# A change to a kernel

A Trainium2 kernel in raw Bass. Each change is traced through the code before it is run; then its result is given, and at the end why.

## The inputs

The reference program's inputs, by name, type and shape:

~~~text
x: float32 [32, 256, 512]
adj: float32 [256, 256]
L0_gnn_wq: float32 [256]
L0_gnn_wk: float32 [256]
L0_gnn_bm: float32 [256]
L1_gnn_W_lang: float32 [512, 512]
L1_gnn_W_grav: float32 [512, 512]
L1_gnn_W_V: float32 [512, 512]
L1_gnn_W_O: float32 [512, 512]
L1_gnn_gate_logit: float32 []
L1_gnn_log_sigma: float32 []
L2_gnn_bias: float32 [512]
L3_gnn_W_lang: float32 [512, 512]
L3_gnn_W_grav: float32 [512, 512]
L3_gnn_W_V: float32 [512, 512]
L3_gnn_W_O: float32 [512, 512]
L3_gnn_gate_logit: float32 []
L3_gnn_log_sigma: float32 []
~~~

## The kernel

This version passes the check below. Parts that the changes do not touch are left out, as marked.

~~~python
from contextlib import ExitStack
import concourse.bass as bass
from concourse import mybir
from concourse.alu_op_type import AluOpType as ALU
F32 = mybir.dt.float32
F32R = mybir.dt.float32r
ACT = mybir.ActivationFunctionType
AX = mybir.AxisListType
P = 128
TILE_ORDER = (2, 1, 0, 3)
U = 512
EPS_LN = 1e-5
EPS_KERNEL = 1e-8
SLOPE = 0.01
DVE_LINKS = 18
def gnn_stack(nc, x, adj, wq, wk, bm, w1l, w1g, w1v, w1o, gate1, sigma1, bias2,
              w3l, w3g, w3v, w3o, gate3, sigma3, out):
    batches, nodes, feats = x.shape
    NT = nodes // P
    FT = feats // P
    TURNS = batches // 2
    x_tiles = x.rearrange("b (t p) n -> p (b t) n", p=P)
    out_tiles = out.rearrange("b (t p) n -> p (b t) n", p=P)
    ctx = ExitStack()
    with ctx:
        def sbuf(name, shape, dtype=F32):
            return ctx.enter_context(nc.sbuf_tensor(name, shape, dtype))
        def sem(name):
            return ctx.enter_context(nc.semaphore(name))
        def sems(name):
            return [sem(f"{name}{s}") for s in range(2)]
        ident = sbuf("ident", [P, P])
        ones = sbuf("ones", [P, 1])
# ... lines 34 to 48 left out
        full = [sbuf(f"full{s}", [P, 8, U]) for s in range(2)]
        X = [f[:, 0:2, :] for f in full]
        CUR = [f[:, 2:4, :] for f in full]
        M = [f[:, 4:8, :] for f in full]
        XS = [sbuf(f"xs{s}", [P, 4, U], F32R) for s in range(2)]
        ZS = [sbuf(f"zs{s}", [P, 8, U], F32R) for s in range(2)]
        VS = [sbuf(f"vs{s}", [P, 4, U], F32R) for s in range(2)]
# ... lines 56 to 73 left out
        rdeg = [sbuf(f"rdeg{s}", [P, 2, NT]) for s in range(2)]
        coef = [sbuf(f"coef{s}", [P, NT]) for s in range(2)]
        psum = [ctx.enter_context(nc.psum_tensor(f"psum{s}", [P, 4, U], F32)) for s in range(2)]
        XH = [t[:, 0:2, :] for t in XS]
        XL = [t[:, 2:4, :] for t in XS]
        def cut(t, a, b, width):
            return t[:, a:b, :].rearrange("p a (c w) -> p (a c) w", w=width)
        HTH = [cut(t, 0, 2, nodes) for t in XS]
        HTL = [cut(t, 2, 4, nodes) for t in XS]
        YTH = [cut(t, 2, 4, nodes) for t in ZS]
        YTL = [cut(t, 4, 6, nodes) for t in ZS]
        VH = [t[:, 0:2, :] for t in VS]
        VL = [t[:, 2:4, :] for t in VS]
        ATT = [[f[:, u, :] for u in (6, 7, 6, 5)] for f in full]
        ATH = [[t[:, u, :] for u in range(4)] for t in VS]
        ATL = [[t[:, u, :] for u in (0, 1, 6, 7)] for t in ZS]
        ZH = [[cut(t, 4 * k, 4 * k + 2, nodes) for k in range(2)] for t in ZS]
        ZL = [[cut(t, 4 * k + 2, 4 * k + 4, nodes) for k in range(2)] for t in ZS]
        KTH = [cut(t, 0, 1, nodes) for t in ZS]
        KTL = [cut(t, 1, 2, nodes) for t in ZS]
        def plain(ap):
            return ap.bitcast(F32)
        def halves(row):
            return row.rearrange("p (t m) -> p t m", m=nodes)
        def squares(row):
            return row.rearrange("p (t m) -> p t m", m=P)
        x_loaded = sems("x_loaded")
# ... lines 101 to 108 left out
        rows_ready = sems("rows_ready")
        cols_exp = sems("cols_exp")
        rows_exp = sems("rows_exp")
        btmp_ready = sems("btmp_ready")
        att_ready = sems("att_ready")
        ath_ready = sems("ath_ready")
        atl_ready = sems("atl_ready")
        att_sum = sems("att_sum")
# ... lines 117 to 123 left out
        res_ready = sems("res_ready")
# ... lines 125 to 151 left out
        kv_done = sems("kv_done")
# ... lines 153 to 182 left out
        def _(sp):
# ... lines 184 to 204 left out
            def load(s, j):
                sp.dma_start(X[s], x_tiles[:, bass.ds((j * 2 + s) * NT, NT), :]).then_inc(x_loaded[s], 16)
            def store(s, j):
                sp.wait_ge(cur_ready[s], j * 8 + 8)
                sp.dma_start(out_tiles[:, bass.ds((j * 2 + s) * NT, NT), :], CUR[s]).then_inc(stored[s], 16)
            sp.wait_ge(prep_pe, 32)
            load(0, 0)
            load(1, 0)
            with sp.Fori(0, TURNS - 1) as i:
                for s in range(2):
                    sp.wait_ge(res_ready[s], i * 8 + 2)
                    load(s, i + 1)
                store(0, i)
# ... lines 218 to 223 left out
        def _(pe):
            mm = nc.tensor.matmul
            def product(dst, terms, late=1, wait=None):
                early = [(a[0], a[2]) for a in terms] + [(a[1], a[2]) if late else (a[0], a[3]) for a in terms]
                last = [(a[0], a[3]) if late else (a[1], a[2]) for a in terms]
                for n, (a, b) in enumerate(early):
                    mm(dst, a, b, start=(n == 0), stop=False)
                if wait:
                    pe.wait_ge(*wait)
                for n, (a, b) in enumerate(last):
                    ins = mm(dst, a, b, start=False, stop=(n == len(last) - 1))
                return ins
            def flip(dst, src):
                return mm(dst, src, ident[:], is_transpose=True, start=True, stop=True)
            pe.wait_ge(ident_ready, 1)
            pe.wait_ge(adj_loaded, 16 * 5)
            for c in range(NT):
                for o in range(NT):
                    last = flip(psum[1][:, 3, c * nodes + o * P:c * nodes + (o + 1) * P],
                                adj_nat[:, o, c * P:(c + 1) * P])
            last.then_inc(adj_t_done, 1)
            for q, (kind, l, src) in enumerate(jobs):
                if q == 1:
                    pe.wait_ge(adj_prep, 1)
                for n in needs[q]:
                    pe.wait_ge(w_loaded[n], 16)
                if q >= 2:
                    pe.wait_ge(prep_out, 4 * (q - 1))
                if kind == "vo":
                    pe.wait_ge(prep_out, 4 * q)
                for t in range(FT):
                    dst = psum[q % 2][:, t, :]
                    for e in range(FT):
# ... lines 257 to 259 left out
                        else:
                            last = flip(dst[:, e * P:(e + 1) * P], src[:, e, t * P:(t + 1) * P])
                    last.then_inc(prep_pe, 1)
            def adj_x(s, j):
                pe.wait_ge(xh_ready[s], j + 1)
                pe.wait_ge(cos_ready[s], j * 2)
                for t in TILE_ORDER:
                    cols = slice(t * P, (t + 1) * P)
                    product(psum[s][:, t, 0:nodes + 2],
                            [(XH[s][:, c, cols], XL[s][:, c, cols], adj_rhs_hi[:, c, :], adj_rhs_lo[:, c, :])
                             for c in range(NT)],
                            late=0, wait=(xl_ready[s], j + 1) if t == TILE_ORDER[0] else None).then_inc(yt_done[s], 1)
            def k_rows(s, j):
                pe.wait_ge(kmat_ready[s], j + 1)
                for t in range(FT):
                    flip(psum[s][:, 2, t * P:(t + 1) * P], squares(M[s][:, 2, :])[:, t, :])
                flip(psum[s][:, 1, 0:P], M[s][:, 3, 0:P]).then_inc(kb_done[s], 1)
            def aggregate(s, j, tiles):
                if 0 in tiles:
                    pe.wait_ge(res_ready[s], j * 8)
                for t in tiles:
                    pe.wait_ge(ath_ready[s], j * 4 + (t + 1))
                    for o, bank in enumerate((3, 0)):
                        for y in (YTH, YTL):
                            mm(psum[s][:, bank, :], y[s][:, t, o * P:(o + 1) * P], ATH[s][t],
                               start=(t == 0 and y is YTH), stop=False)
                    pe.wait_ge(atl_ready[s], j * 4 + (t + 1))
                    for o, bank in enumerate((3, 0)):
                        last = mm(psum[s][:, bank, :], YTH[s][:, t, o * P:(o + 1) * P], ATL[s][t],
                                  start=False, stop=(t == FT - 1))
                        if t == FT - 1:
                            last.then_inc(agg_done[s], 1)
            def softmax_sums(s, j):
                pe.wait_ge(att_sum[s], j * 3 + 3)
                for t in range(FT):
                    last = mm(psum[s][:, 2, t:t + 1], ATT[s][3][:, t * P:(t + 1) * P], ones[:],
                              start=True, stop=True)
                last.then_inc(s_done[s], 1)
            def sum_rows(s, j):
                pe.wait_ge(smat_ready[s], j + 1)
                for t in range(FT):
                    last = flip(psum[s][:, 1, t * P:(t + 1) * P], squares(M[s][:, 3, :])[:, t, :])
                last.then_inc(rb_done[s], 1)
            def transpose_x(s, j, l):
                for n in range(NT):
                    pe.wait_ge(cur_ready[s], j * 8 + (4 * l + n + 1))
                    for d in range(FT):
                        c = (d % 2) * nodes + n * P
                        last = flip(psum[s][:, 1 + d // 2, c:c + P], CUR[s][:, n, d * P:(d + 1) * P])
                        if n == NT - 1 and d % 2:
                            last.then_inc(ht_done[s], 1)
            def project(s, j, l, kind, e):
                if kind == 0 and e == 0:
                    pe.wait_ge(hth_ready[s], j * 4 + (2 * l + 2))
                bank = (3, 0, 1, 2)[2 * kind + e // 2]
                wh, wl = w_hi[l]["lg"[kind]], w_lo[l]["lg"[kind]]
                cols = slice(e * P, (e + 1) * P)
                last = product(psum[s][:, bank, (e % 2) * nodes:(e % 2 + 1) * nodes],
                               [(wh[:, d, cols], wl[:, d, cols], HTH[s][:, d, :], HTL[s][:, d, :])
                                for d in range(FT)],
                               wait=(htl_ready[s], j * 4 + (2 * l + 2)) if kind == 0 and e == 0 else None)
                if e % 2:
                    last.then_inc(z_done[s], 1)
            def gram(s, j, l, kind, n):
                if n == 0:
                    pe.wait_ge(zl_ready[s], j * 8 + (4 * l + 2 * kind + 1))
                    pe.wait_ge(zh_ready[s], j * 8 + (4 * l + 2 * kind + 2))
                zh, zl = ZH[s][kind], ZL[s][kind]
                cols = slice(n * P, (n + 1) * P)
                hi = [(zh[:, e, cols], zh[:, e, :]) for e in range(FT)]
                lo = [p for e in range(FT) for p in ((zh[:, e, cols], zl[:, e, :]), (zl[:, e, cols], zh[:, e, :]))]
                for i, (a, b) in enumerate(hi + lo):
                    if n == 0 and i == len(hi):
                        pe.wait_ge(zl_ready[s], j * 8 + (4 * l + 2 * kind + 2))
                    last = mm(psum[s][:, (3, 1)[kind], n * nodes:(n + 1) * nodes], a, b,
                              start=(i == 0), stop=(i == 3 * FT - 1))
                if n == NT - 1:
                    last.then_inc(gram_done[s], 1)
            def values(s, j, l, n):
                cols = slice(n * P, (n + 1) * P)
                wh, wl = w_hi[l]["vo"], w_lo[l]["vo"]
                product(psum[s][:, 2 * n, :],
                        [(HTH[s][:, d, cols], HTL[s][:, d, cols], wh[:, d, :], wl[:, d, :])
                         for d in range(FT)]).then_inc(v_done[s], 1)
            def norm_rows(s, j, l):
                pe.wait_ge(mat_ready[s], j * 2 + (l + 1))
                pe.wait_ge(vl_ready[s], j * 4 + (2 * l + 1))
                for t in range(4):
                    last = flip(psum[s][:, 0, t * P:(t + 1) * P], squares(M[s][:, 2, :])[:, t, :])
                last.then_inc(bc_done[s], 1)
            def transpose_k(s, j, l, lo_next=None):
                pe.wait_ge(k_ready[s], j * 2 + (l + 1))
                if l == 1 and lo_next is not None:
                    pe.wait_ge(ytl_ready[s], lo_next * 4 + 4)
                for m in range(NT):
                    for n in range(NT):
                        last = flip(psum[s][:, 3, m * nodes + n * P:m * nodes + (n + 1) * P],
                                    halves(M[s][:, 0, :])[:, n, m * P:(m + 1) * P])
                last.then_inc(kt_done[s], 1)
            def mix_values(s, j, l, lo_next=None):
                pe.wait_ge(kth_ready[s], j * 2 + (l + 1))
                pe.wait_ge(vl_ready[s], j * 4 + (2 * l + 2))
                for n in range(NT):
                    if n == 1 and lo_next is not None:
                        pe.wait_ge(dq_ready[s], lo_next + 1)
                    cols = slice(n * P, (n + 1) * P)
                    product(psum[s][:, n, :],
                            [(KTH[s][:, m, cols], KTL[s][:, m, cols], VH[s][:, m, :], VL[s][:, m, :])
                             for m in range(NT)],
                            late=0, wait=(ktl_ready[s], j * 2 + (l + 1)) if n == 0 else None).then_inc(kv_done[s], 1)
            def layer2(s, j):
                pe.wait_ge(x2h_ready[s], j * 2 + 2)
                for m in range(NT):
                    cols = slice(m * P, (m + 1) * P)
                    product(psum[s][:, 2 + m, :],
                            [(w2_hi[:, n, cols], w2_lo[:, n, cols], XH[s][:, n, :], XL[s][:, n, :])
                             for n in range(NT)],
                            wait=(x2l_ready[s], j * 2 + 2) if m == 0 else None).then_inc(l2_done[s], 1)
            def first_layer(s, j):
                adj_x(s, j)
                k_rows(s, j)
                aggregate(s, j, (0, 1, 2, 3))
                softmax_sums(s, j)
                sum_rows(s, j)
                transpose_x(s, j, 0)
# ... lines 385 to 401 left out
            def seam_slot(s, js, l, r, jr, jn):
                if jr is not None:
                    norm_rows(r, jr, 1)
                for e in range(3):
                    project(s, js, l, 0, e)
                if jn is not None:
                    adj_x(r, jn)
                project(s, js, l, 0, 3)
                project(s, js, l, 1, 0)
                if jn is not None:
                    k_rows(r, jn)
                if jr is not None:
                    transpose_k(r, jr, 1, jn)
                project(s, js, l, 1, 1)
                if jr is not None:
                    mix_values(r, jr, 1, jn)
                project(s, js, l, 1, 2)
                project(s, js, l, 1, 3)
                if jn is not None:
                    aggregate(r, jn, (0, 1))
                gram(s, js, l, 0, 0)
                if jn is not None:
                    aggregate(r, jn, (2, 3))
                gram(s, js, l, 0, 1)
                if jn is not None:
                    softmax_sums(r, jn)
                gram(s, js, l, 1, 0)
                if jn is not None:
                    sum_rows(r, jn)
                gram(s, js, l, 1, 1)
                values(s, js, l, 0)
                values(s, js, l, 1)
                if jn is not None:
                    transpose_x(r, jn, 0)
            def tail(r, j):
                norm_rows(r, j, 1)
                transpose_k(r, j, 1)
                mix_values(r, j, 1)
            first_layer(0, 0)
            seam_slot(0, 0, 0, 1, None, 0)
            with pe.Fori(0, TURNS - 1) as i:
                middle_slot(1, i, 0, 0, i)
                middle_slot(0, i, 1, 1, i)
                seam_slot(1, i, 1, 0, i, i + 1)
# ... lines 446 to 452 left out
        def _(act):
            def run(dst, src, func=ACT.Copy, **kw):
                return nc.scalar.activation(dst, src, func, **kw)
            act.wait_ge(small_loaded, 16 * 7)
            for l in range(2):
                run(gate_tmp[:, l, 0:1], gate_in[:, l, 0:1], ACT.Exp, scale=-1.0).then_inc(gate_exp, 1)
                run(inv_s2[l][:], gate_in[:, l, 1:2], ACT.Exp, scale=-2.0).then_inc(gate_exp, 1)
            for q, (kind, l, _) in enumerate(jobs):
                if kind == "o":
                    continue
                for t in range(FT):
                    act.wait_ge(prep_pe, 4 * q + t + 1)
                    run(w_hi[l][kind][:, t, :], psum[q % 2][:, t, :]).then_inc(prep_hi, 1)
            def split_x(s, j):
                act.wait_ge(x_loaded[s], j * 16 + 16)
                act.wait_ge(v_done[s], j * 4)
                run(XH[s], X[s]).then_inc(xh_ready[s], 1)
            def split_adj_x(s, j):
                for n, t in enumerate(TILE_ORDER):
                    act.wait_ge(yt_done[s], j * 4 + (n + 1))
                    run(YTH[s][:, t, :], psum[s][:, t, 0:nodes]).then_inc(yth_ready[s], 1)
            def softmax_columns(s, j):
                act.wait_ge(dq_ready[s], j + 1)
                run(a_col[s][:], dq[s][:], ACT.Exp)
                run(b_col[s][:], dq[s][:], ACT.Exp, scale=SLOPE).then_inc(cols_exp[s], 1)
            def softmax_rows(s, j):
                act.wait_ge(rows_ready[s], j * 2 + 1)
                run(M[s][:, 1, :], M[s][:, 1, :], ACT.Exp, scale=SLOPE - 1.0).then_inc(rows_exp[s], 1)
                act.wait_ge(rows_ready[s], j * 2 + 2)
                run(M[s][:, 0, :], M[s][:, 0, :], ACT.Exp, scale=1.0 - SLOPE).then_inc(rows_exp[s], 1)
            def low_slope(s, j, t):
                if t == 0:
                    act.wait_ge(cols_exp[s], j + 1)
                    act.wait_ge(rows_exp[s], j * 2 + 1)
                if t == 2:
                    act.wait_ge(att_sum[s], j * 3 + 1)
                run(ATT[s][t], M[s][:, 1, :], scale=b_col[s][:, t:t + 1]).then_inc(btmp_ready[s], 1)
            def split_att(s, j, t):
                if t == 0:
                    act.wait_ge(kv_done[s], j * 4)
                act.wait_ge(att_ready[s], j * 4 + (t + 1))
                run(ATH[s][t], ATT[s][t]).then_inc(ath_ready[s], 1)
            def sum_row(s, j):
                act.wait_ge(rb_done[s], j + 1)
                run(M[s][:, 0, :], psum[s][:, 1, :]).then_inc(rrow_ready[s], 1)
            def relu_rows(s, j):
                for o in range(NT):
                    act.wait_ge(scaled_ready[s], j * 2 + (o + 1))
                    run(M[s][:, 1 + o, :], M[s][:, 1 + o, :], ACT.Relu,
                        bias=bm_col[:, o:o + 1]).then_inc(relu_ready[s], 1)
            def split_xt(s, j, l):
                for h in range(2):
                    act.wait_ge(ht_done[s], j * 4 + (2 * l + h + 1))
                    run(XH[s][:, h, :], psum[s][:, 1 + h, :]).then_inc(hth_ready[s], 1)
            def split_z(s, j, l, kind, part):
                act.wait_ge(z_done[s], j * 8 + (4 * l + 2 * kind + part + 1))
                run(ZS[s][:, 4 * kind + part, :],
                    psum[s][:, (3, 0, 1, 2)[2 * kind + part], :]).then_inc(zh_ready[s], 1)
            def split_v(s, j, l, n):
                act.wait_ge(v_done[s], j * 4 + (2 * l + n + 1))
                run(VH[s][:, n, :], psum[s][:, 2 * n, :]).then_inc(vh_ready[s], 1)
            def sq_row(s, j, l):
                act.wait_ge(bc_done[s], j * 2 + (l + 1))
                run(M[s][:, 3, 0:nodes], psum[s][:, 0, nodes:2 * nodes]).then_inc(sqrow_ready[s], 1)
            def gauss(s, j, l):
                act.wait_ge(dist_ready[s], j * 2 + (l + 1))
                m = halves(M[s][:, 1, :])
                for n in range(NT):
                    last = run(m[:, n, :], m[:, n, :], ACT.Exp, scale=inv_s2[l][:], bias=gbias[s][:, n:n + 1])
                last.then_inc(gauss_ready[s], 1)
            def split_kt(s, j, l):
                act.wait_ge(kt_done[s], j * 2 + (l + 1))
                run(ZS[s][:, 0, :], psum[s][:, 3, :]).then_inc(kth_ready[s], 1)
            def split_x2(s, j):
                for n in range(NT):
                    act.wait_ge(cur_ready[s], j * 8 + (2 + n + 1))
                    run(XH[s][:, n, :], CUR[s][:, n, :]).then_inc(x2h_ready[s], 1)
            def attention(s, j, t):
                low_slope(s, j, t)
                low_slope(s, j, t + 1)
                split_att(s, j, t)
                split_att(s, j, t + 1)
            def first_layer(s, j):
                split_x(s, j)
                split_adj_x(s, j)
                softmax_columns(s, j)
                softmax_rows(s, j)
                attention(s, j, 0)
                attention(s, j, 2)
                sum_row(s, j)
                relu_rows(s, j)
                split_xt(s, j, 0)
            def middle_slot(s, js, l, r, jr):
                sq_row(r, jr, 0)
                gauss(r, jr, 0)
                split_z(s, js, l, 0, 0)
                split_z(s, js, l, 0, 1)
                split_kt(r, jr, 0)
                split_z(s, js, l, 1, 0)
                split_x2(r, jr)
                split_z(s, js, l, 1, 1)
                split_v(s, js, l, 0)
                split_xt(r, jr, 1)
                split_v(s, js, l, 1)
            def seam_slot(s, js, l, r, jr, jn):
                if jr is not None:
                    sq_row(r, jr, 1)
                if jn is not None:
                    split_x(r, jn)
                if jr is not None:
                    gauss(r, jr, 1)
                split_z(s, js, l, 0, 0)
                if jn is not None:
                    split_adj_x(r, jn)
                split_z(s, js, l, 0, 1)
                if jn is not None:
                    softmax_columns(r, jn)
                if jr is not None:
                    split_kt(r, jr, 1)
                if jn is not None:
                    softmax_rows(r, jn)
                split_z(s, js, l, 1, 0)
                if jn is not None:
                    attention(r, jn, 0)
                    attention(r, jn, 2)
                split_z(s, js, l, 1, 1)
                if jn is not None:
                    sum_row(r, jn)
                    relu_rows(r, jn)
                split_v(s, js, l, 0)
                split_v(s, js, l, 1)
                if jn is not None:
                    split_xt(r, jn, 0)
            def tail(r, j):
                sq_row(r, j, 1)
                gauss(r, j, 1)
                split_kt(r, j, 1)
            first_layer(0, 0)
            seam_slot(0, 0, 0, 1, None, 0)
            with act.Fori(0, TURNS - 1) as i:
                middle_slot(1, i, 0, 0, i)
                middle_slot(0, i, 1, 1, i)
                seam_slot(1, i, 1, 0, i, i + 1)
# ... lines 596 to 602 left out
        def _(dve):
# ... lines 604 to 607 left out
            def own(s, j, ins):
                links[s] += 1
                ins.then_inc(dve_link[s], 1)
                dve.wait_ge(dve_link[s], j * DVE_LINKS + links[s])
            def low(dst, src, hi):
                return tt(dst, src, plain(hi), ALU.subtract)
            prep = [0]
            def link(ins):
                prep[0] += 1
                ins.then_inc(prep_link, 1)
                dve.wait_ge(prep_link, prep[0])
# ... lines 619 to 652 left out
            def norm_stats(s, j, layer):
                for n in range(NT):
                    dve.wait_ge(res_ready[s], j * 8 + (2 * layer + n + 1))
                    ins = nc.vector.bn_stats(stats[s][:, n, :], CUR[s][:, n, :])
                ins.then_inc(stats_ready[s], 1)
                dve.wait_ge(stats_ready[s], j * 4 + (layer + 1))
                nc.vector.tensor_copy(count[s][:], stats[s][:, 0, 0:1])
                for n in range(NT):
                    ins = nc.vector.bn_aggr(mv[s][:, n, :], stats[s][:, n, :])
                ins.then_inc(mean_ready[s], 1)
                dve.wait_ge(mean_ready[s], j * 4 + (layer + 1))
                ts(veps[s][:], mv[s][:, :, 1], EPS_LN, None, ALU.add).then_inc(var_ready[s], 1)
            def normalise(s, j, layer):
                dve.wait_ge(rstd_ready[s], j * 4 + (layer + 1))
                for n in range(NT):
                    ins = ts(CUR[s][:, n, :], CUR[s][:, n, :], mv[s][:, n, 0:1], rstd[s][:, n:n + 1],
                             ALU.subtract, ALU.mult)
                    ins.then_inc(cur_ready[s], 1)
            def split_adj_x(s, j):
                def lo(n):
                    t = TILE_ORDER[n]
                    dve.wait_ge(yth_ready[s], j * 4 + (n + 1))
                    low(YTL[s][:, t, :], psum[s][:, t, 0:nodes], YTH[s][:, t, :]).then_inc(ytl_ready[s], 1)
                lo(0)
                lo(1)
                dve.wait_ge(yth_ready[s], j * 4 + 4)
                own(s, j, nc.vector.tensor_copy(qk[s][:], psum[s][:, :, nodes:nodes + 2]))
                own(s, j, nc.vector.reduce_max(qmax_col[s][:], qk[s][:, :, 0], AX.X))
                nc.vector.tensor_copy(squares(M[s][:, 2, :]), qk[s][:, :, 1:2].to_broadcast([P, FT, P]))
                nc.vector.tensor_copy(M[s][:, 3, 0:P],
                                      qmax_col[s][:].to_broadcast([P, P])).then_inc(kmat_ready[s], 1)
                lo(2)
                lo(3)
            def softmax_args(s, j):
                dve.wait_ge(kb_done[s], j + 1)
                own(s, j, nc.vector.reduce_max(qmax[s][:], psum[s][:, 1, 0:P], AX.X))
                ts(dq[s][:], qk[s][:, :, 0], qmax[s][:], None, ALU.subtract).then_inc(dq_ready[s], 1)
                ts(M[s][:, 1, :], psum[s][:, 2, :], qmax[s][:], 0.0, ALU.add,
                   ALU.max).then_inc(rows_ready[s], 1)
            def softmax_row(s, j):
                ts(M[s][:, 0, :], psum[s][:, 2, :], qmax[s][:], 0.0, ALU.add,
                   ALU.min).then_inc(rows_ready[s], 1)
            def attention(s, j, t):
                dve.wait_ge(rows_exp[s], j * 2 + 2)
                dve.wait_ge(btmp_ready[s], j * 4 + (t + 1))
                stt(ATT[s][t], M[s][:, 0, :], a_col[s][:, t:t + 1], ATT[s][t],
                    ALU.mult, ALU.max).then_inc(att_ready[s], 1)
            def split_att(s, j, t):
                dve.wait_ge(ath_ready[s], j * 4 + (t + 1))
                low(ATL[s][t], ATT[s][t], ATH[s][t]).then_inc(atl_ready[s], 1)
            def sum_squares(s, j):
                dve.wait_ge(s_done[s], j + 1)
                own(s, j, nc.vector.reciprocal(rsum[s][:], psum[s][:, 2, 0:FT]))
                nc.vector.tensor_copy(squares(M[s][:, 3, :]),
                                      rsum[s][:].unsqueeze(2).to_broadcast([P, FT, P])).then_inc(smat_ready[s], 1)
            def scale_agg(s, j):
                dve.wait_ge(rrow_ready[s], j + 1)
                for o, bank in enumerate((3, 0)):
                    dve.wait_ge(agg_done[s], j * 2 + (o + 1))
                    tt(M[s][:, 1 + o, :], psum[s][:, bank, :], M[s][:, 0, :],
                       ALU.mult).then_inc(scaled_ready[s], 1)
            def add_x(s, j):
                dve.wait_ge(stored[s], j * 16)
                for o in range(NT):
                    dve.wait_ge(relu_ready[s], j * 2 + (o + 1))
                    ins = tt(CUR[s][:, o, :], M[s][:, 1 + o, :], X[s][:, o, :], ALU.add)
                    ins.then_inc(res_ready[s], 1)
            def split_xt(s, j, l):
                for h in range(2):
                    dve.wait_ge(hth_ready[s], j * 4 + (2 * l + h + 1))
                    low(XL[s][:, h, :], psum[s][:, 1 + h, :], XH[s][:, h, :]).then_inc(htl_ready[s], 1)
            def split_z(s, j, l, kind, part):
                dve.wait_ge(zh_ready[s], j * 8 + (4 * l + 2 * kind + part + 1))
                low(ZS[s][:, 4 * kind + 2 + part, :], psum[s][:, (3, 0, 1, 2)[2 * kind + part], :],
                    ZS[s][:, 4 * kind + part, :]).then_inc(zl_ready[s], 1)
            def split_v(s, j, l, n):
                dve.wait_ge(vh_ready[s], j * 4 + (2 * l + n + 1))
                low(VL[s][:, n, :], psum[s][:, 2 * n, :], VH[s][:, n, :]).then_inc(vl_ready[s], 1)
            def cosine_start(s, j, l):
                dve.wait_ge(gram_done[s], j * 4 + (2 * l + 1))
                for n in range(NT):
                    nc.vector.tensor_tensor_reduce(
                        squares(M[s][:, 2, :])[:, n, :], psum[s][:, 3, n * (nodes + P):n * (nodes + P) + P], ident[:],
                        1.0, 0.0, ALU.mult, ALU.add, diag[s][:, 0, n:n + 1])
                own(s, j, stt(halves(M[s][:, 0, :]), halves(psum[s][:, 3, :]), 0.0, adj_off[:],
                              ALU.max, ALU.mult))
                ts(sq_l[s][:], diag[s][:, 0, :], EPS_KERNEL ** 2, None, ALU.max)
            def gauss_start(s, j, l):
                dve.wait_ge(gram_done[s], j * 4 + (2 * l + 2))
                for n in range(NT):
                    ins = nc.vector.tensor_tensor_reduce(
                        squares(M[s][:, 2, :])[:, 2 + n, :], psum[s][:, 1, n * (nodes + P):n * (nodes + P) + P], ident[:],
                        1.0, 0.0, ALU.mult, ALU.add, diag[s][:, 1, n:n + 1])
                own(s, j, ins)
                own(s, j, ts(rnq[s][:, 1, :], diag[s][:, 1, :], -0.5, None, ALU.mult))
                ts(gbias[s][:], rnq[s][:, 1, :], inv_s2[l][:], None, ALU.mult).then_inc(sq_ready[s], 1)
            def norm_squares(s, j, l):
                dve.wait_ge(rn_ready[s], j * 2 + (l + 1))
                nc.vector.tensor_copy(
                    squares(M[s][:, 2, :]),
                    rnq[s][:].rearrange("p a b -> p (a b)").unsqueeze(2).to_broadcast([P, 4, P])
                ).then_inc(mat_ready[s], 1)
            def kernel_rows(s, j, l):
                dve.wait_ge(sqrow_ready[s], j * 2 + (l + 1))
                tt(halves(M[s][:, 1, :]), halves(psum[s][:, 1, :]),
                   M[s][:, 3:4, 0:nodes].to_broadcast([P, NT, nodes]), ALU.add).then_inc(dist_ready[s], 1)
                m = halves(M[s][:, 0, :])
                for n in range(NT):
                    ins = stt(m[:, n, :], psum[s][:, 0, 0:nodes], rnq[s][:, 0, n:n + 1], m[:, n, :],
                              ALU.mult, ALU.mult, accum_out=deg[s][:, 0, n:n + 1])
                ins.then_inc(cos_ready[s], 1)
            def kernel_mix(s, j, l):
                dve.wait_ge(gauss_ready[s], j * 2 + (l + 1))
                dve.wait_ge(cos_ready[s], j * 2 + (l + 1))
                m, g = halves(M[s][:, 0, :]), halves(M[s][:, 1, :])
                for n in range(NT):
                    ins = stt(g[:, n, :], g[:, n, :], 1.0, adj_off[:, n, :], ALU.min, ALU.mult,
                              accum_out=deg[s][:, 1, n:n + 1])
                own(s, j, ins)
                ts(degm[s][:], deg[s][:], EPS_KERNEL, None, ALU.max)
                own(s, j, ts(g, g, mix[l][:, 1:2], None, ALU.mult))
                own(s, j, nc.vector.reciprocal(rdeg[s][:], degm[s][:]))
                own(s, j, stt(coef[s][:], rdeg[s][:, 0, :], mix[l][:, 0:1], degm[s][:, 1, :],
                              ALU.mult, ALU.mult))
                for n in range(NT):
                    ins = stt(m[:, n, :], m[:, n, :], coef[s][:, n:n + 1], g[:, n, :], ALU.mult, ALU.add)
                ins.then_inc(k_ready[s], 1)
            def split_kt(s, j, l):
                dve.wait_ge(kth_ready[s], j * 2 + (l + 1))
                low(ZS[s][:, 1, :], psum[s][:, 3, :], ZS[s][:, 0, :]).then_inc(ktl_ready[s], 1)
            def add_kv(s, j, l):
                for n in range(NT):
                    dve.wait_ge(kv_done[s], j * 4 + (2 * l + n + 1))
                    stt(CUR[s][:, n, :], psum[s][:, n, :], rdeg[s][:, 1, n:n + 1], CUR[s][:, n, :],
                        ALU.mult, ALU.add).then_inc(res_ready[s], 1)
            def split_x2(s, j):
                for n in range(NT):
                    dve.wait_ge(x2h_ready[s], j * 2 + (n + 1))
                    low(XL[s][:, n, :], CUR[s][:, n, :], XH[s][:, n, :]).then_inc(x2l_ready[s], 1)
            def add_bias2(s, j):
                for m in range(NT):
                    dve.wait_ge(l2_done[s], j * 2 + (m + 1))
                    tt(CUR[s][:, m, :], psum[s][:, 2 + m, :], bias2_row[:], ALU.add).then_inc(res_ready[s], 1)
            def first_layer(s, j):
                split_adj_x(s, j)
                softmax_args(s, j)
                softmax_row(s, j)
                for t in range(FT):
                    attention(s, j, t)
                    split_att(s, j, t)
                sum_squares(s, j)
                scale_agg(s, j)
                add_x(s, j)
                norm_stats(s, j, 0)
                normalise(s, j, 0)
                split_xt(s, j, 0)
            def middle_slot(s, js, l, r, jr):
                kernel_rows(r, jr, 0)
                kernel_mix(r, jr, 0)
                split_z(s, js, l, 0, 0)
                split_z(s, js, l, 0, 1)
                split_kt(r, jr, 0)
                add_kv(r, jr, 0)
                norm_stats(r, jr, 1)
                split_z(s, js, l, 1, 0)
                normalise(r, jr, 1)
                split_x2(r, jr)
                split_z(s, js, l, 1, 1)
                cosine_start(s, js, l)
                add_bias2(r, jr)
                norm_stats(r, jr, 2)
                normalise(r, jr, 2)
# ... lines 825 to 829 left out
            def seam_slot(s, js, l, r, jr, jn):
                if jr is not None:
                    kernel_rows(r, jr, 1)
                    kernel_mix(r, jr, 1)
                split_z(s, js, l, 0, 0)
                if jn is not None:
                    end_batch_links(r)
                    split_adj_x(r, jn)
                split_z(s, js, l, 0, 1)
                if jn is not None:
                    softmax_args(r, jn)
                if jr is not None:
                    split_kt(r, jr, 1)
                if jn is not None:
                    softmax_row(r, jn)
                split_z(s, js, l, 1, 0)
                if jn is not None:
                    attention(r, jn, 0)
                    attention(r, jn, 1)
                if jr is not None:
                    add_kv(r, jr, 1)
                if jn is not None:
                    for t in range(2):
                        split_att(r, jn, t)
                    for t in range(2, 4):
                        attention(r, jn, t)
                split_z(s, js, l, 1, 1)
                if jn is not None:
                    for t in range(2, 4):
                        split_att(r, jn, t)
                if jr is not None:
                    norm_stats(r, jr, 3)
                    normalise(r, jr, 3)
                cosine_start(s, js, l)
                if jn is not None:
                    sum_squares(r, jn)
                    scale_agg(r, jn)
                    add_x(r, jn)
                    norm_stats(r, jn, 0)
                gauss_start(s, js, l)
                split_v(s, js, l, 0)
                if jn is not None:
                    normalise(r, jn, 0)
                norm_squares(s, js, l)
                split_v(s, js, l, 1)
                if jn is not None:
                    split_xt(r, jn, 0)
            def end_batch_links(s):
                assert links[s] in (0, DVE_LINKS), links
                links[s] = 0
            def tail(r, j):
                kernel_rows(r, j, 1)
                kernel_mix(r, j, 1)
                split_kt(r, j, 1)
                add_kv(r, j, 1)
                norm_stats(r, j, 3)
                normalise(r, j, 3)
            first_layer(0, 0)
            seam_slot(0, 0, 0, 1, None, 0)
            with dve.Fori(0, TURNS - 1) as i:
                middle_slot(1, i, 0, 0, i)
                middle_slot(0, i, 1, 1, i)
                seam_slot(1, i, 1, 0, i, i + 1)
                seam_slot(0, i + 1, 0, 1, i, i + 1)
# ... lines 894 to 898 left out
        @block.gpsimd
        def _(pool):
            nc.gpsimd.memset(ident[:], 0.0).then_inc(zeros_ready, 1)
            pool.wait_ge(zeros_ready, 1)
            nc.gpsimd.affine_select(out=ident[:], in_=ident[:], compare_op=ALU.not_equal, fill=1.0, base=0,
                                    pattern=[[-1, P]], channel_multiplier=1).then_inc(ident_ready, 1)
            def split_x(s, j):
                pool.wait_ge(xh_ready[s], j + 1)
                nc.gpsimd.tensor_tensor(XL[s], X[s], plain(XH[s]), ALU.subtract).then_inc(xl_ready[s], 1)
            def add_att(s, j, tiles):
                for t in tiles:
                    pool.wait_ge(atl_ready[s], j * 4 + (t + 1))
                    if t > 1:
                        pool.wait_ge(att_sum[s], j * 3 + (t - 1))
                    nc.gpsimd.tensor_tensor(ATT[s][t], ATT[s][t - 1], ATT[s][t], ALU.add).then_inc(att_sum[s], 1)
            def inverse_std(s, j, layer):
                pool.wait_ge(var_ready[s], j * 4 + (layer + 1))
                nc.gpsimd.tensor_tensor(rstd[s][:], veps[s][:], minus_half[:], ALU.pow).then_inc(rstd_ready[s], 1)
            def inverse_norm(s, j, l):
                pool.wait_ge(sq_ready[s], j * 2 + (l + 1))
                nc.gpsimd.tensor_tensor(rnq[s][:, 0, :], sq_l[s][:], minus_half[:],
                                        ALU.pow).then_inc(rn_ready[s], 1)
            def middle_slot(s, js, l, r, jr):
                inverse_std(r, jr, 1)
                inverse_std(r, jr, 2)
                inverse_norm(s, js, l)
            def seam_slot(s, js, l, r, jr, jn):
                if jn is not None:
                    split_x(r, jn)
                if jn is not None:
                    add_att(r, jn, (1, 2))
                if jr is not None:
                    inverse_std(r, jr, 3)
                if jn is not None:
                    add_att(r, jn, (3,))
                    inverse_std(r, jn, 0)
                inverse_norm(s, js, l)
            split_x(0, 0)
            add_att(0, 0, (1, 2, 3))
            inverse_std(0, 0, 0)
            seam_slot(0, 0, 0, 1, None, 0)
            with pool.Fori(0, TURNS - 1) as i:
                middle_slot(1, i, 0, 0, i)
                middle_slot(0, i, 1, 1, i)
                seam_slot(1, i, 1, 0, i, i + 1)
                seam_slot(0, i + 1, 0, 1, i, i + 1)
            e = TURNS - 1
            middle_slot(1, e, 0, 0, e)
# ... lines 947 to 949 left out
_INS = ["x", "adj", "L0_gnn_wq", "L0_gnn_wk", "L0_gnn_bm",
# ... lines 951 to 953 left out
_OUTS = [((32, 256, 512), "float32")]
def kernel(**inputs):
# ... lines 956 to 961 left out
    for name in _INS:
# ... lines 963 to 966 left out
        args.append(nc.dram_tensor(f"in_{name}_dram", a.shape, _mybir.dt.from_np(a.dtype), kind="ExternalInput").ap())
    for i, (shape, dtype) in enumerate(_OUTS):
        dt = _mybir.dt.from_np(_np.dtype(dtype))
        args.append(nc.dram_tensor(f"out_{i}_dram", shape, dt, kind="ExternalOutput").ap())
# ... lines 971 to 974 left out
~~~

## The check

Each version is built for the chip and then run in the instruction-level simulator with its race detector on. The run must end, and the outputs must be finite and agree with the reference within bounds. A version can fail by a data race, a semaphore race, a deadlock, NaN or inf, wrong values, a read of memory that it has not written, or a refusal by the build. The simulator fills memory that was never written with NaN and refuses most reads of bytes that still belong to an earlier tile. The race detector takes semaphore waits and drains, with what follows from them, as order. Queue order serves between TensorE's matmuls and transposes, except in the row-tile case below; on another engine it does not order a compute instruction's write after an earlier compute instruction's read, whatever the distance. It also counts as data races, when nothing orders them, two engines on one PSUM bank and 32-partition quadrant, reads included; two matmuls from different row tiles of one tiling mode into one bank and quadrant; and two Pool instructions in which different Q7 cores both read or both write the same 16 partitions, the cores being counted from each operand's start partition. A wait on an engine's compute instruction covers its earlier compute instructions. Most reads of SBUF or PSUM bytes last written under another tensor's name are refused, padding included.

## Change 1, to the kernel above

~~~diff
--- before.py
+++ after.py
@@ -84,7 +84,7 @@
         YTL = [cut(t, 4, 6, nodes) for t in ZS]
         VH = [t[:, 0:2, :] for t in VS]
         VL = [t[:, 2:4, :] for t in VS]
-        ATT = [[f[:, u, :] for u in (6, 7, 6, 5)] for f in full]
+        ATT = [[f[:, u, :] for u in (6, 7, 7, 5)] for f in full]
         ATH = [[t[:, u, :] for u in range(4)] for t in VS]
         ATL = [[t[:, u, :] for u in (0, 1, 6, 7)] for t in ZS]
         ZH = [[cut(t, 4 * k, 4 * k + 2, nodes) for k in range(2)] for t in ZS]
@@ -274,9 +274,9 @@
                 for t in range(FT):
                     flip(psum[s][:, 2, t * P:(t + 1) * P], squares(M[s][:, 2, :])[:, t, :])
                 flip(psum[s][:, 1, 0:P], M[s][:, 3, 0:P]).then_inc(kb_done[s], 1)
-            def aggregate(s, j, tiles):
-                if 0 in tiles:
-                    pe.wait_ge(res_ready[s], j * 8)
+            def aggregate(s, j, tiles, jp=None):
+                if jp is not None:
+                    pe.wait_ge(res_ready[s], jp * 8 + 7)
                 for t in tiles:
                     pe.wait_ge(ath_ready[s], j * 4 + (t + 1))
                     for o, bank in enumerate((3, 0)):
@@ -292,7 +292,7 @@
             def softmax_sums(s, j):
                 pe.wait_ge(att_sum[s], j * 3 + 3)
                 for t in range(FT):
-                    last = mm(psum[s][:, 2, t:t + 1], ATT[s][3][:, t * P:(t + 1) * P], ones[:],
+                    last = mm(psum[s][:, 2, t:t + 1], ATT[s][0][:, t * P:(t + 1) * P], ones[:],
                               start=True, stop=True)
                 last.then_inc(s_done[s], 1)
             def sum_rows(s, j):
@@ -418,21 +418,19 @@
                 project(s, js, l, 1, 2)
                 project(s, js, l, 1, 3)
                 if jn is not None:
-                    aggregate(r, jn, (0, 1))
+                    aggregate(r, jn, (0, 1), jr)
                 gram(s, js, l, 0, 0)
                 if jn is not None:
+                    softmax_sums(r, jn)
                     aggregate(r, jn, (2, 3))
+                    sum_rows(r, jn)
                 gram(s, js, l, 0, 1)
-                if jn is not None:
-                    softmax_sums(r, jn)
                 gram(s, js, l, 1, 0)
-                if jn is not None:
-                    sum_rows(r, jn)
                 gram(s, js, l, 1, 1)
                 values(s, js, l, 0)
+                if jn is not None:
+                    transpose_x(r, jn, 0)
                 values(s, js, l, 1)
-                if jn is not None:
-                    transpose_x(r, jn, 0)
             def tail(r, j):
                 norm_rows(r, j, 1)
                 transpose_k(r, j, 1)
@@ -475,17 +473,17 @@
                 act.wait_ge(dq_ready[s], j + 1)
                 run(a_col[s][:], dq[s][:], ACT.Exp)
                 run(b_col[s][:], dq[s][:], ACT.Exp, scale=SLOPE).then_inc(cols_exp[s], 1)
-            def softmax_rows(s, j):
-                act.wait_ge(rows_ready[s], j * 2 + 1)
-                run(M[s][:, 1, :], M[s][:, 1, :], ACT.Exp, scale=SLOPE - 1.0).then_inc(rows_exp[s], 1)
-                act.wait_ge(rows_ready[s], j * 2 + 2)
-                run(M[s][:, 0, :], M[s][:, 0, :], ACT.Exp, scale=1.0 - SLOPE).then_inc(rows_exp[s], 1)
+            def softmax_row(s, j, row):
+                act.wait_ge(rows_ready[s], j * 2 + (row + 1))
+                run(M[s][:, 1 - row, :], M[s][:, 1 - row, :], ACT.Exp,
+                    scale=(SLOPE - 1.0, 1.0 - SLOPE)[row]).then_inc(rows_exp[s], 1)
             def low_slope(s, j, t):
                 if t == 0:
                     act.wait_ge(cols_exp[s], j + 1)
                     act.wait_ge(rows_exp[s], j * 2 + 1)
                 if t == 2:
                     act.wait_ge(att_sum[s], j * 3 + 1)
+                    act.wait_ge(atl_ready[s], j * 4 + 2)
                 run(ATT[s][t], M[s][:, 1, :], scale=b_col[s][:, t:t + 1]).then_inc(btmp_ready[s], 1)
             def split_att(s, j, t):
                 if t == 0:
@@ -527,18 +525,22 @@
                 for n in range(NT):
                     act.wait_ge(cur_ready[s], j * 8 + (2 + n + 1))
                     run(XH[s][:, n, :], CUR[s][:, n, :]).then_inc(x2h_ready[s], 1)
-            def attention(s, j, t):
-                low_slope(s, j, t)
-                low_slope(s, j, t + 1)
-                split_att(s, j, t)
-                split_att(s, j, t + 1)
+            def attention(s, j):
+                softmax_row(s, j, 0)
+                low_slope(s, j, 0)
+                softmax_row(s, j, 1)
+                low_slope(s, j, 1)
+                split_att(s, j, 0)
+                split_att(s, j, 1)
+                low_slope(s, j, 2)
+                low_slope(s, j, 3)
+                split_att(s, j, 2)
+                split_att(s, j, 3)
             def first_layer(s, j):
                 split_x(s, j)
                 split_adj_x(s, j)
                 softmax_columns(s, j)
-                softmax_rows(s, j)
-                attention(s, j, 0)
-                attention(s, j, 2)
+                attention(s, j)
                 sum_row(s, j)
                 relu_rows(s, j)
                 split_xt(s, j, 0)
@@ -570,19 +572,16 @@
                 if jr is not None:
                     split_kt(r, jr, 1)
                 if jn is not None:
-                    softmax_rows(r, jn)
+                    attention(r, jn)
                 split_z(s, js, l, 1, 0)
-                if jn is not None:
-                    attention(r, jn, 0)
-                    attention(r, jn, 2)
                 split_z(s, js, l, 1, 1)
                 if jn is not None:
                     sum_row(r, jn)
                     relu_rows(r, jn)
                 split_v(s, js, l, 0)
+                if jn is not None:
+                    split_xt(r, jn, 0)
                 split_v(s, js, l, 1)
-                if jn is not None:
-                    split_xt(r, jn, 0)
             def tail(r, j):
                 sq_row(r, j, 1)
                 gauss(r, j, 1)
@@ -780,11 +779,10 @@
             def split_kt(s, j, l):
                 dve.wait_ge(kth_ready[s], j * 2 + (l + 1))
                 low(ZS[s][:, 1, :], psum[s][:, 3, :], ZS[s][:, 0, :]).then_inc(ktl_ready[s], 1)
-            def add_kv(s, j, l):
-                for n in range(NT):
-                    dve.wait_ge(kv_done[s], j * 4 + (2 * l + n + 1))
-                    stt(CUR[s][:, n, :], psum[s][:, n, :], rdeg[s][:, 1, n:n + 1], CUR[s][:, n, :],
-                        ALU.mult, ALU.add).then_inc(res_ready[s], 1)
+            def add_kv(s, j, l, n):
+                dve.wait_ge(kv_done[s], j * 4 + (2 * l + n + 1))
+                stt(CUR[s][:, n, :], psum[s][:, n, :], rdeg[s][:, 1, n:n + 1], CUR[s][:, n, :],
+                    ALU.mult, ALU.add).then_inc(res_ready[s], 1)
             def split_x2(s, j):
                 for n in range(NT):
                     dve.wait_ge(x2h_ready[s], j * 2 + (n + 1))
@@ -797,9 +795,11 @@
                 split_adj_x(s, j)
                 softmax_args(s, j)
                 softmax_row(s, j)
-                for t in range(FT):
+                for t in (0, 2):
                     attention(s, j, t)
+                    attention(s, j, t + 1)
                     split_att(s, j, t)
+                    split_att(s, j, t + 1)
                 sum_squares(s, j)
                 scale_agg(s, j)
                 add_x(s, j)
@@ -812,7 +812,8 @@
                 split_z(s, js, l, 0, 0)
                 split_z(s, js, l, 0, 1)
                 split_kt(r, jr, 0)
-                add_kv(r, jr, 0)
+                add_kv(r, jr, 0, 0)
+                add_kv(r, jr, 0, 1)
                 norm_stats(r, jr, 1)
                 split_z(s, js, l, 1, 0)
                 normalise(r, jr, 1)
@@ -842,38 +843,41 @@
                     split_kt(r, jr, 1)
                 if jn is not None:
                     softmax_row(r, jn)
-                split_z(s, js, l, 1, 0)
+                if jr is not None:
+                    add_kv(r, jr, 1, 0)
                 if jn is not None:
                     attention(r, jn, 0)
                     attention(r, jn, 1)
                 if jr is not None:
-                    add_kv(r, jr, 1)
-                if jn is not None:
-                    for t in range(2):
-                        split_att(r, jn, t)
-                    for t in range(2, 4):
-                        attention(r, jn, t)
+                    add_kv(r, jr, 1, 1)
+                if jn is not None:
+                    split_att(r, jn, 0)
+                    split_att(r, jn, 1)
+                split_z(s, js, l, 1, 0)
+                if jn is not None:
+                    attention(r, jn, 2)
+                    attention(r, jn, 3)
+                    split_att(r, jn, 2)
+                    split_att(r, jn, 3)
                 split_z(s, js, l, 1, 1)
                 if jn is not None:
-                    for t in range(2, 4):
-                        split_att(r, jn, t)
+                    sum_squares(r, jn)
                 if jr is not None:
                     norm_stats(r, jr, 3)
                     normalise(r, jr, 3)
-                cosine_start(s, js, l)
-                if jn is not None:
-                    sum_squares(r, jn)
+                if jn is not None:
                     scale_agg(r, jn)
                     add_x(r, jn)
                     norm_stats(r, jn, 0)
+                cosine_start(s, js, l)
                 gauss_start(s, js, l)
+                if jn is not None:
+                    normalise(r, jn, 0)
                 split_v(s, js, l, 0)
-                if jn is not None:
-                    normalise(r, jn, 0)
                 norm_squares(s, js, l)
+                if jn is not None:
+                    split_xt(r, jn, 0)
                 split_v(s, js, l, 1)
-                if jn is not None:
-                    split_xt(r, jn, 0)
             def end_batch_links(s):
                 assert links[s] in (0, DVE_LINKS), links
                 links[s] = 0
@@ -881,7 +885,8 @@
                 kernel_rows(r, j, 1)
                 kernel_mix(r, j, 1)
                 split_kt(r, j, 1)
-                add_kv(r, j, 1)
+                add_kv(r, j, 1, 0)
+                add_kv(r, j, 1, 1)
                 norm_stats(r, j, 3)
                 normalise(r, j, 3)
             first_layer(0, 0)
@@ -905,12 +910,13 @@
             def split_x(s, j):
                 pool.wait_ge(xh_ready[s], j + 1)
                 nc.gpsimd.tensor_tensor(XL[s], X[s], plain(XH[s]), ALU.subtract).then_inc(xl_ready[s], 1)
-            def add_att(s, j, tiles):
-                for t in tiles:
-                    pool.wait_ge(atl_ready[s], j * 4 + (t + 1))
+            def add_att(s, j):
+                pool.wait_ge(atl_ready[s], j * 4 + 1)
+                for t in range(1, FT):
+                    pool.wait_ge(att_ready[s], j * 4 + (t + 1))
                     if t > 1:
                         pool.wait_ge(att_sum[s], j * 3 + (t - 1))
-                    nc.gpsimd.tensor_tensor(ATT[s][t], ATT[s][t - 1], ATT[s][t], ALU.add).then_inc(att_sum[s], 1)
+                    nc.gpsimd.tensor_tensor(ATT[s][0], ATT[s][0], ATT[s][t], ALU.add).then_inc(att_sum[s], 1)
             def inverse_std(s, j, layer):
                 pool.wait_ge(var_ready[s], j * 4 + (layer + 1))
                 nc.gpsimd.tensor_tensor(rstd[s][:], veps[s][:], minus_half[:], ALU.pow).then_inc(rstd_ready[s], 1)
@@ -926,15 +932,14 @@
                 if jn is not None:
                     split_x(r, jn)
                 if jn is not None:
-                    add_att(r, jn, (1, 2))
+                    add_att(r, jn)
                 if jr is not None:
                     inverse_std(r, jr, 3)
                 if jn is not None:
-                    add_att(r, jn, (3,))
                     inverse_std(r, jn, 0)
                 inverse_norm(s, js, l)
             split_x(0, 0)
-            add_att(0, 0, (1, 2, 3))
+            add_att(0, 0)
             inverse_std(0, 0, 0)
             seam_slot(0, 0, 0, 1, None, 0)
             with pool.Fori(0, TURNS - 1) as i:
~~~

### Trace

1. The hunks, in order.
   - `ATT` slots go from (6,7,6,5) to (6,7,7,5), so tiles 0..3 are M2, M3, M3, M1.
   - PE `aggregate` waits for `res_ready >= jp*8+7` in place of `j*8`. Banks 3 and 0.
   - PE `softmax_sums` reads `ATT[s][0]` (M2) in place of `ATT[s][3]`. Bank 2.
   - PE `seam_slot`: `softmax_sums`, `sum_rows` and `transpose_x` come earlier.
   - ACT `softmax_rows` becomes `softmax_row(row)`, and `low_slope` at t=2 gains a wait for `atl_ready >= j*4+2`.
   - ACT `attention` becomes one block of both row exponentials, four `low_slope` and four `split_att`. It now stands in the seam wholly before `split_z(1,0)`.
   - DVE `add_kv` takes `n`. The DVE `first_layer` and `seam_slot` are reordered.
   - Pool `add_att` accumulates into ATT[0], waits on `atl_ready` once and on `att_ready` for each tile, and is a single call.

2. The slots. Does tile 2 destroy tile 1 in M3 too early? Tile 1 is read by ACT `split_att(1)`, DVE `split_att(1)`, and Pool at t=1. `low_slope(2)` waits for `att_sum >= j*3+1`, which covers Pool, and `atl_ready >= j*4+2`, which covers DVE. DVE had itself waited for `ath_ready >= j*4+2`, so the ACT read is covered. M3 is free when written.

3. Pool sums. At t=1, `atl_ready >= j*4+1` shows that both splits of tile 0 are done before M2 is overwritten, and `att_ready >= j*4+2` shows that tile 1 is final. At t=2 and t=3 the waits are `att_ready` 3 and 4 (for j=0), plus `att_sum` 1 and 2. After three increments M2 holds ATT0+ATT1+ATT2+ATT3, and `softmax_sums` reads M2 after `att_sum >= j*3+3`. The value is complete.

4. Can `sum_squares` write M3 while DVE `split_att(2)` still reads it? `s_done` follows `att_ready` 4, which precedes `split_att(2)` on DVE, so that wait does not cover the read. The next line does: `own(s, j, nc.vector.reciprocal(...))` waits on `dve_link`, and a wait on an engine's compute instruction covers its earlier compute instructions. The copy into M3 comes after that wait. Pool's M3 read at t=2 precedes `att_sum` 3. For M2, `scale_agg` follows the `s_done` wait. For M1, it follows `agg_done`, behind which stands `atl_ready` 4.

5. The weaker wait in `aggregate`. Per batch `res_ready` counts 2 for `add_x`, 2 for `add_kv` at l=0, 2 for `add_bias2`, then 7 and 8 for `add_kv` at l=1. Value `jp*8+7` means that bank 0 has been read by `add_kv(...,0)`. Bank 3 was read by `split_kt`, and `mix_values` waited for `ktl_ready`. Bank 1 may still be under read by `add_kv(...,1)`, but its next writer is `sum_rows`, behind `smat_ready`, which DVE raises later. The different banks do not collide. For the calls with tile 0, jp None concerns only batch 0, where the old threshold was 0.

6. `first_layer(0, 0)` by hand, s=0, j=0. ACT: row 0 exp (`rows_exp` 1), low 0 (`btmp` 1), row 1 exp (`rows_exp` 2), low 1 (`btmp` 2), then `split_att(0)` waits for `att_ready` 1. DVE: attention 0 and 1 give `att_ready` 2, then the two splits wait for `ath_ready` 1 and 2 and give `atl_ready` 2. Pool gives `att_sum` 1. ACT passes into low 2 and low 3, DVE attention 2 and 3 give `att_ready` 4, and ACT splits 2 and 3. No other stream stands between these, so this part ends.

7. The first seam, `seam_slot(0, 0, 0, 1, None, 0)`: s=0, js=0, l=0, r=1, jr None, jn=0. Do the ACT and DVE orders agree?
   - ACT, after `split_z(0,0)`, `split_adj_x(1)`, `split_z(0,1)` and `softmax_columns(1)`: `attention(r, jn)`, then `split_z(s, js, l, 1, 0)`, then `split_z(s, js, l, 1, 1)`.
   - DVE, after `softmax_row(1)`: attention 0, attention 1, `split_att` 0, `split_att` 1, then `split_z(s, js, l, 1, 0)`, then attention 2 and 3.

8. Values at that place.
   - DVE: attention 0 and 1 raise `att_ready[1]` to 2, and the splits raise `atl_ready[1]` to 2. `split_z(0,0,0,1,0)` then runs `dve.wait_ge(zh_ready[s], j * 8 + (4 * l + 2 * kind + part + 1))` = `zh_ready[0] >= 3`.
   - `zh_ready[0]` stands at 2, from ACT `split_z` (0,0) and (0,1). The third increment is ACT `split_z(1,0)`.
   - ACT: inside `attention(1, 0)`, low 2 passes (`att_sum[1]` 1, `atl_ready[1]` 2) and low 3 passes. Then `split_att(1, 0, 2)` runs `act.wait_ge(att_ready[s], j * 4 + (t + 1))` = `att_ready[1] >= 3`.
   - `att_ready[1]` stands at 2. The third increment comes from `attention(r, jn, 2)` on DVE, queued behind the blocked `split_z`.

9. Can anything else break that circle? In the printed code `zh_ready` is raised only in ACT `split_z`, and `att_ready` only in DVE `attention`. The two engines' streams run in order, and a wait holds everything after it. PE cannot help: `project(1,0)` and `project(1,1)` may have raised `z_done[0]` to 3, but that is not what either side waits for. Pool stops at t=2 on `att_ready[1] >= 3`. In the code before, ACT issued `split_z(1,0)` before `attention(r, jn, 0)`, so DVE's wait was always met. The circle is ACT waits for DVE attention 2, and DVE waits for ACT `split_z(1,0)`.

10. The remaining places. `sum_squares` ahead of `norm_stats(jr,3)` needs `s_done`, which rests on `att_sum` 3 and the earlier `gram(0,0)`, with no loop of its own. `add_x` still follows `normalise(jr,3)`, so the store can proceed. `transpose_x(r)` before `values(1)` writes banks 1 and 2 of `psum[r]`: bank 1 was read by `sum_row` and bank 2 by the reciprocal, both finished before `cur_ready`. The DVE, ACT and PE orders there agree. The left-out middle slot and the last seams do not touch the first seam.

11. Weighing. No earlier access was found unordered, and the new M3 and M2 uses are covered by waits. The hold-up in step 8 does not depend on timing: it occurs in the first seam, before the loop, on every schedule. The forecast is that ACT and DVE wait on each other there and the run never ends.

Verdict before the run: it deadlocks (chance of passing: 2 in 100).

### Result

The version deadlocked.

~~~text
DeadlockException: Deadlock detected!
simulate(): machine quiescent with 52 timeline(s) still parked — deadlock:
  core 0 I-2559: parked on SemWait { wait: SyncWait { sync_type: semaphore, id: 127, ant_name: Some("att_ready1"), wait_mode: sem_ge_imm, wait_value: Some(3), wait_reg: None }, receive_overhead_ns: 8 }
  core 0 I-3132: parked on SemWait { wait: SyncWait { sync_type: semaphore, id: 168, ant_name: Some("zh_ready0"), wait_mode: sem_ge_imm, wait_value: Some(3), wait_reg: None }, receive_overhead_ns: 7 }
  core 0 I-4069: parked on SemWait { wait: SyncWait { sync_type: semaphore, id: 127, ant_name: Some("att_ready1"), wait_mode: sem_ge_imm, wait_value: Some(3), wait_reg: None }, receive_overhead_ns: 8 }
[cut]
~~~

## Trying a fix

Step 8 found it: I-2559 and I-4069 are parked on `att_ready1` for 3, I-3132 on `zh_ready0` for 3; the message is cut. Moving DVE `split_z(s, js, l, 1, 0)` behind the whole attention block matches ACT's new order, which stays.

~~~diff
--- before.py
+++ after.py
@@ -854,5 +854,4 @@
                     split_att(r, jn, 0)
                     split_att(r, jn, 1)
-                split_z(s, js, l, 1, 0)
                 if jn is not None:
                     attention(r, jn, 2)
@@ -860,4 +859,5 @@
                     split_att(r, jn, 2)
                     split_att(r, jn, 3)
+                split_z(s, js, l, 1, 0)
                 split_z(s, js, l, 1, 1)
                 if jn is not None:
~~~

DVE attention 2 and 3 no longer wait behind `zh_ready[0]`, so ACT finishes its block and reaches `split_z(1,0)`. PE needs that split's `zl_ready` only at `gram(1,0)`, after `sum_rows`, so no new circle appears. Semaphore totals and `DVE_LINKS` stay the same. The remaining risk is a race in the reused M2 and M3 slots or in a left-out seam, hidden until now; the printed waits appear to cover it. Chance of passing: 87 in 100.

The patched version passed the check.

The run confirms that the circle is gone and that no race or wrong value shows in the simulator; the patched version was not run on a chip. The patch cures the fault and adds no wait. It gives up the place of DVE's `split_z(s, js, l, 1, 0)` ahead of attention 2 and 3. By the printed waits, keeping DVE's order, dividing ACT's block after `split_att(s, j, 1)` and issuing its `split_z` there would also break the circle.

## Why change 1 failed

The deciding rule is that a blocked wait holds the later instructions of its own stream; it comes from the code's structure and the message. The debugging page of the Trainium skill names an unsatisfiable set of waits as a usual cause of hangs. Before the change both engines placed `split_z(s, js, l, 1, 0)` before the attention tiles. A chip would hang as well, since no increment depends on timing; not run there.

The trace in hindsight. The forecast was right. Step 8 decided it, with the stream orders from step 7, and both hold.

The failing run confirms the stall. The closings in steps 5 and 10, on the `jp * 8 + 7` threshold and the earlier `transpose_x`, are not tested by it. The patched version keeps those lines and passes the check, which supports them in the simulator, though no run tested one of them alone. Step 10's remark on the left-out middle slot did not carry the verdict.

To carry over. When one engine's work is gathered into a block and another engine's copy stays interleaved with a second stage, list the streams in order for each slot that changed. Check that no wait's increment is queued behind another wait whose own increment, directly or through further engines, comes only after the first wait.
